# A change to a kernel

A Trainium2 kernel in raw Bass. Each change is traced through the code before it is run; then its result is given, and at the end why.

## The inputs

The reference program's inputs, by name, type and shape:

~~~text
x: float32 [4, 512, 128]
ctx_1024: float32 [4, 77, 128]
condB_tau: float32 [4]
fside_BxS2_0: float32 [4, 77]
condB_pt: float32 [4]
_lenS2: int32 [4]
L0_xcond_Wq: float32 [128, 128]
L0_xcond_bq: float32 [128]
L0_xcond_Wk: float32 [128, 128]
L0_xcond_bk: float32 [128]
L0_xcond_Wv: float32 [128, 128]
L0_xcond_bv: float32 [128]
L0_xcond_Wo: float32 [128, 128]
L0_xcond_bo: float32 [128]
L0_ffn_ln_gamma: float32 [128]
L0_ffn_ln_beta: float32 [128]
L0_ffn_Wr: float32 [8, 128]
L0_ffn_W12: float32 [8, 1024, 128]
L0_ffn_W3: float32 [8, 128, 512]
L1_xcond_Wq: float32 [128, 128]
L1_xcond_bq: float32 [128]
L1_xcond_Wk: float32 [128, 128]
L1_xcond_bk: float32 [128]
L1_xcond_Wv: float32 [128, 128]
L1_xcond_bv: float32 [128]
L1_xcond_Wo: float32 [128, 128]
L1_xcond_bo: float32 [128]
L1_ffn_w1: float32 [512, 128]
L1_ffn_conv_w: float32 [512, 1, 3]
L1_ffn_conv_b: float32 [512]
L1_ffn_w2: float32 [128, 512]
L2_xcond_W_a: float32 [128, 128]
L2_xcond_W_c: float32 [128, 256]
L2_ffn_Wqkv: float32 [6, 128, 3072]
L2_ffn_q_scale: float32 [6, 64]
L2_ffn_k_scale: float32 [6, 64]
L2_ffn_Wo: float32 [6, 1024, 128]
L2_ffn_ln_g: float32 [6, 128]
L2_ffn_ln_b: float32 [6, 128]
L2_ffn_W1: float32 [6, 128, 682]
L2_ffn_b1: float32 [6, 682]
L2_ffn_W2: float32 [6, 341, 128]
L2_ffn_b2: float32 [6, 128]
L3_xcond_Wq: float32 [128, 128]
L3_xcond_bq: float32 [128]
L3_xcond_Wk: float32 [128, 128]
L3_xcond_bk: float32 [128]
L3_xcond_Wv: float32 [128, 128]
L3_xcond_bv: float32 [128]
L3_xcond_Wo: float32 [128, 128]
L3_xcond_bo: float32 [128]
L3_ffn_Wg: float32 [8, 128]
L3_ffn_W1: float32 [8, 128, 512]
L3_ffn_b1: float32 [8, 512]
L3_ffn_W2: float32 [8, 512, 128]
L3_ffn_b2: float32 [8, 128]
~~~

## The kernel

This version passes the check below. Parts that the changes do not touch are left out, as marked.

~~~python
from contextlib import ExitStack
import numpy as np
import concourse.bass as bass
from concourse import mybir
F32 = mybir.dt.float32
BF16 = mybir.dt.bfloat16
I32 = mybir.dt.int32
U32 = mybir.dt.uint32
ALU = mybir.AluOpType
ACT = mybir.ActivationFunctionType
AX = mybir.AxisListType
B, S, D, L = 4, 512, 128, 77
NT = B * S // 128
H = 16
E = 8
DEPTH = 6
CAP0 = 640
CAP3 = 538
ROUND = float(3 << 22)
NEG = -1.0e30
ENGINES = ("tensor", "vector", "scalar", "gpsimd", "sync")
class Program:
    def __init__(self, nc, ctx):
        self.nc, self.ctx = nc, ctx
        self.queue = {e: [] for e in ENGINES}
        self.sems, self.count = {}, {}
        for e in ENGINES:
            self.semaphore(e)
    def semaphore(self, name):
        self.sems[name] = self.ctx.enter_context(self.nc.semaphore("s_" + name))
        self.count[name] = 0
    def step(self, engine, fn, after):
        self.count[engine] += 1
        self.queue[engine].append((fn, list(flat(after)), engine, 1))
        return (engine, self.count[engine])
    def pe(self, fn, *after):
        return self.step("tensor", fn, after)
    def dve(self, fn, *after):
        return self.step("vector", fn, after)
    def act(self, fn, *after):
        return self.step("scalar", fn, after)
    def pool(self, fn, *after):
        return self.step("gpsimd", fn, after)
    def load(self, group, out, in_, *after, engine="sync"):
        if group not in self.sems:
            self.semaphore(group)
        self.count[group] += 16
        self.queue[engine].append((lambda e: e.dma_start(out, in_), list(flat(after)), group, 16))
    def loaded(self, group):
        return (group, self.count[group])
    def barrier(self):
        now = [(e, self.count[e]) for e in ENGINES[:4]]
        for e in ENGINES:
            self.queue[e].append((None, now, None, 0))
        return now
    def emit(self, engine, eng):
        seen = {}
        for fn, after, sem, by in self.queue[engine]:
            for name, value in after:
                if seen.get(name, 0) < value:
                    eng.wait_ge(self.sems[name], value)
                    seen[name] = value
            if fn is not None:
                fn(eng).then_inc(self.sems[sem], by)
def flat(tokens):
    for t in tokens:
        if t is None:
            continue
        if isinstance(t, list):
            yield from flat(t)
        else:
            yield t
def matmuls(*group):
    def run(e):
        for out, lhsT, rhs, start, stop in group:
            last = e.matmul(out, lhsT, rhs, start=start, stop=stop, skip_group_check=True)
        return last
    return run
def transposes(*group):
    def run(e):
        for out, in_, ident in group:
            last = e.transpose(out, in_, ident)
        return last
    return run
def bc(ap, axis, n):
    ap = ap.unsqueeze(axis)
    shape = list(ap.shape)
    shape[axis] = n
    return ap.to_broadcast(shape)
def build(nc, d, kept, out, stages):
    ctx = ExitStack()
    with ctx:
        P = Program(nc, ctx)
        WORDS = 51600
        mem = ctx.enter_context(nc.sbuf_tensor("mem", [128, WORDS], F32))
        ps = ctx.enter_context(nc.psum_tensor("ps", [128, 8, 512], F32))
        at = [0]
        def words(n):
            a = at[0]
            at[0] += n
            assert at[0] <= WORDS, at[0]
            return mem[:, a:a + n]
        def view(ap, pat, **k):
            return ap.rearrange(pat, **k)
        def tile3(a, b):
            return view(words(a * b), "p (a b) -> p a b", a=a)
        def tile4(a, b, c):
            return view(words(a * b * c), "p (a b c) -> p a b c", a=a, b=b)
        X = tile3(NT, D)
        XN = tile3(NT, D)
        xT = tile3(B, 32 + S)
        ident = words(128)
# ... lines 113 to 132 left out
        st = tile3(NT, 6)
        mv = tile3(NT, 2)
        va, rs, rt = words(NT), words(NT), words(NT)
        xw = {}
        def xweights(n):
            xw[n] = {k: words(128) for k in ("Wq", "Wk", "Wv", "Wo", "bv", "bo")}
            xw[n].update({k: words(1) for k in ("bq", "bk")})
# ... lines 140 to 142 left out
        for _ in range(2):
# ... lines 144 to 157 left out
        free = {b: None for b in range(8)}
# ... lines 159 to 181 left out
        for t, n in ((w1T, "w1T"), (w2T, "w2T"), (cvw, "cvw"), (cvb, "cvb"), (Wa, "Wa"), (WcT, "WcT"), (lng, "lng"),
                     (lnb, "lnb"), (WrT, "WrT"), (WgT, "WgT")):
            P.load(g, t, d[n])
        def load_l2(i, *after):
            w, g = l2[i % 2], f"l2_{i}"
            P.load(g, w["Wqkv"], d["Wqkv"][i], *after)
            P.load(g, w["Wo"], d["L2Wo"][i])
            P.load(g, w["W1"], d["W1"][i])
            P.load(g, w["W2"][:, 0:2, :], d["W2"][i, 0:256, :].rearrange("(c p) n -> p c n", p=128))
            P.load(g, w["W2"][0:85, 2, :], d["W2"][i, 256:341, :])
            P.load(g, w["b1"], d["b1"][i])
            P.load(g, w["g"], d["ln_g"][i])
            P.load(g, w["b"], d["ln_b"][i])
            P.load(g, w["b2"][0:1], d["b2"][i])
            P.load(g, w["qs"], d["qks"][i].partition_broadcast(128))
# ... lines 197 to 219 left out
        P.barrier()
        def rsqrt(y, a, tmp, *after):
            yi, ai = y.bitcast(I32), a.bitcast(I32)
            t = P.dve(lambda e: e.tensor_scalar(yi, ai, 1, None, ALU.arith_shift_right), *after)
            t = P.dve(lambda e: e.tensor_scalar(yi, yi, -1.0, float(0x5F3759DF), ALU.mult, ALU.add), t)
            for _ in range(3):
                t = P.dve(lambda e: e.tensor_tensor(tmp, y, y, ALU.mult), t)
                t = P.dve(lambda e: e.scalar_tensor_tensor(tmp, tmp, -0.5, a, ALU.mult, ALU.mult), t)
                t = P.dve(lambda e: e.scalar_tensor_tensor(y, tmp, 1.5, y, ALU.add, ALU.mult), t)
            return t
        def layernorm(src, dst, *after, before_write=None):
            for i in range(NT):
                a = P.dve(lambda e, i=i: e.bn_stats(st[:, i, :], src[:, i, :]), *after)
            for i in range(NT):
                a = P.dve(lambda e, i=i: e.bn_aggr(mv[:, i, :], st[:, i, :]), a)
            a = P.dve(lambda e: e.tensor_scalar(va, mv[:, :, 1], 1e-5, None, ALU.add), a)
            a = rsqrt(rs, va, rt, a)
            return [P.dve(lambda e, i=i: e.tensor_scalar(dst[:, i, :], src[:, i, :], mv[:, i, 0:1], rs[:, i:i + 1],
                                                         ALU.subtract, ALU.mult), a, before_write) for i in range(NT)]
        def turn(src, ready, bank, evac):
            got = []
            for b in range(B):
                k = bank[b % len(bank)]
                t = P.pe(transposes(*[(ps[:, k, 128 * j:128 * j + 128], src[:, 4 * b + j, :], ident)
                                      for j in range(4)]), ready[4 * b:4 * b + 4], free[k])
                free[k] = evac(b, ps[:, k, :], t)
                got.append(free[k])
            return got
        def to_xT(b, p, t):
            return P.act(lambda e: e.activation(xT[:, b, 32:32 + S], p, ACT.Copy), t)
        def chunk(b):
            return xT[:, b, 32:32 + S]
        def tokens(i):
            return xT[:, i // 4, 32 + 128 * (i % 4):160 + 128 * (i % 4)]
        def add_rows(b, k, t):
            free[k] = P.dve(lambda e: e.tensor_tensor(X[:, 4 * b:4 * b + 4, :], X[:, 4 * b:4 * b + 4, :],
                                                      view(ps[:, k, :], "p (a c) -> p a c", a=4), ALU.add), t)
            return free[k]
        def xcond(n):
# ... lines 259 to 291 left out
            NU = 2 * NT
            scored, exped, attd, sub_done = {}, {}, {}, {}
            pb_free, pts_free, rc_free = [None, None], [None, None], [None, None]
            def score(u):
                i, hf, r = u // 2, u % 2, u % 2
                b = i // 4
                ms = []
                for j in range(2):
                    o = ps[:, 2 * r + j, 0:4 * L]
                    h0 = 8 * hf + 4 * j
                    ms += [(o, ones3[0:3, 0:128], view(dl3[0:3, b], "p h l -> p (h l)"), True, False),
                           (o, qT[:, b, 128 * (i % 4):128 * (i % 4) + 128],
                            view(kbd[:, b, h0:h0 + 4, :], "p h l -> p (h l)"), False, True)]
                scored[u] = P.pe(matmuls(*ms), q[b], kb[b], free[2 * r])
            def soft(u):
                r = u % 2
                sc = view(ps[:, 2 * r:2 * r + 2, 0:4 * L], "p a (h l) -> p a h l", h=4)
                m = view(mx[r], "p (a h) -> p a h", a=2)
                o = view(pb[r], "p (a h l) -> p a h l", a=2, h=4)
                t = P.dve(lambda e: e.tensor_reduce(m, sc, AX.X, ALU.max), scored[u])
                t = P.dve(lambda e: e.tensor_tensor(o, sc, bc(m, 3, L), ALU.subtract), t, pb_free[r])
                free[2 * r] = t
                exped[u] = P.act(lambda e: e.activation(pb[r], pb[r], ACT.Exp), t)
            def values(u):
# ... lines 316 to 335 left out
                if hf == 1:
                    z = i % 2
                    t = P.dve(lambda e: e.reciprocal(rc[z], av[:, z, :, 8]), t)
                    attd[i] = P.dve(lambda e: e.tensor_tensor(view(att[:, i, :], "p (h c) -> p h c", h=H),
                                                              av[:, z, :, 0:8], bc(rc[z], 2, 8), ALU.mult), t)
            def project(b):
                t = P.pe(transposes(*[(ps[:, 7, 128 * j:128 * j + 128], att[:, 4 * b + j, :], ident)
                                      for j in range(4)]), attd[4 * b + 3], free[7])
                t = P.act(lambda e: e.activation(oT, ps[:, 7, :], ACT.Copy), t)
                t = P.pe(matmuls(*[m for j in range(4) for m in (
                    (ps[:, 7, 128 * j:128 * j + 128], oT[:, 128 * j:128 * j + 128], w["Wo"], True, False),
                    (ps[:, 7, 128 * j:128 * j + 128], onesf[0:1, :], w["bo"][0:1], False, True))]), t)
                add_rows(b, 7, t)
# ... lines 349 to 357 left out
            free[6] = None
        def gates(probs, gate, k_major, cap, *after):
            m8, ix, ixf = tile3(NT, 8), tile3(NT, 8), tile3(2, NT)
            oh = tile4(2, NT, E)
# ... lines 362 to 400 left out
            return P.dve(lambda e: e.tensor_tensor(gate, kept[:, 0], kept[:, 1], ALU.add), t2)
        def softmax8(lg, probs, eps, *after):
            m, s = words(NT), words(NT)
            t = P.dve(lambda e: e.tensor_reduce(m, lg, AX.X, ALU.max), *after)
            t = P.dve(lambda e: e.tensor_tensor(probs, lg, bc(m, 2, E), ALU.subtract), t)
            t = P.act(lambda e: e.activation(probs, probs, ACT.Exp), t)
            t = P.dve(lambda e: e.tensor_reduce(s, probs, AX.X, ALU.add), t)
            if eps:
                t = P.dve(lambda e: e.tensor_scalar(s, s, eps, None, ALU.add), t)
            t = P.dve(lambda e: e.reciprocal(s, s), t)
            return P.dve(lambda e: e.tensor_tensor(probs, probs, bc(s, 2, E), ALU.mult), t)
        def router(wT, lg, xt, lo, hi):
            t = P.pe(matmuls(*[(ps[:, 2, E * i:E * i + E], tokens(i), wT, True, True) for i in range(NT)]), xt, small, free[2])
            free[2] = P.dve(lambda e: e.tensor_scalar(lg, view(ps[:, 2, 0:NT * E], "p (t e) -> p t e", e=E), lo, hi,
                                                      ALU.max, ALU.min), t)
            return free[2]
        def experts(up, ups, down, bias, ready):
            hT = [tile3(4, 512) for _ in range(2)]
            hfree = [None, None]
# ... lines 420 to 462 left out
            def affine(b, p, t):
                return P.act(lambda e: e.activation(chunk(b), p, ACT.Identity, bias=lnb, scale=lng), t, small)
# ... lines 465 to 468 left out
            def up(e, c, b, o, cell, hfree):
                r = cell % 3
                k = 2 * r
                t = P.pe(matmuls((ps[:, k, :], W12[:, e, 128 * c:128 * c + 128], chunk(b), True, True),
                                 (ps[:, k + 1, :], W12[:, e, 512 + 128 * c:640 + 128 * c], chunk(b), True, True)),
                         xt[b], wl, free[k], free[k + 1])
                a = P.act(lambda en: en.activation(sg[r], ps[:, k, :], ACT.Silu), t, sgf[r])
                m = P.dve(lambda en: en.tensor_tensor(o, ps[:, k + 1, :], sg[r], ALU.mult), a, hfree)
                sgf[r] = free[k] = free[k + 1] = m
                return m
# ... lines 479 to 494 left out
            def up(e, c, b, o, cell, hfree):
                k = cell % 6
                t = P.pe(matmuls((ps[:, k, :], W1[:, e, 128 * c:128 * c + 128], chunk(b), True, True)), xt[b], wl, free[k])
                free[k] = P.act(lambda en: en.activation(o, ps[:, k, :], ACT.Gelu, bias=b1[:, e, c:c + 1]), t, hfree)
                return free[k]
            experts(up, 1, W2, b2, (gt, gate))
            P.barrier()
        def load_moe0():
            at[0] = base
            W12 = tile3(E, 1024)
            W3 = tile4(E, 4, 128)
            for e in range(E):
                P.load("moe0", W12[:, e, :], d["W12T"][e])
                P.load("moe0", W3[:, e], d["W3T"][e])
        def load_moe3():
            at[0] = base
            W1 = tile3(E, 512)
            W2 = tile4(E, 4, 128)
            b1 = tile3(E, 4)
            b2 = tile3(E, 128)
            for e in range(E):
                P.load("moe3", W1[:, e, :], d["L3W1"][e])
                P.load("moe3", W2[:, e], d["L3W2"][e].rearrange("(c p) n -> p c n", p=128))
            P.load("moe3", b1, d["L3b1"])
            P.load("moe3", b2[0:1], d["L3b2"])
        def l1_ffn():
# ... lines 521 to 546 left out
            w2d = P.dve(lambda e: e.tensor_scalar(view(wq2, "p c n -> p (c n)"), wt, 1.0, None, ALU.min), a)
            def scales(src, *after):
                o = amax if len(src.shape) == 3 else view(amax, "p (b t) -> p b t", b=B)
                t = P.dve(lambda e: e.tensor_reduce(o, src, AX.X, ALU.max, apply_absolute_value=True), *after)
                t = P.dve(lambda e: e.tensor_scalar(amax, amax, 1e-5, None, ALU.max), t)
                t1 = P.dve(lambda e: e.tensor_scalar(inv, amax, 1.0 / 127, None, ALU.mult), t)
                t = P.dve(lambda e: e.reciprocal(sc1, amax), t)
                return P.dve(lambda e: e.tensor_scalar(sc1, sc1, 127.0, None, ALU.mult), t), t1
# ... lines 555 to 567 left out
            def back(b):
                out = []
                for j in range(4):
                    i = 4 * b + j
                    k = 4 + i % 2
                    t = P.pe(transposes(*[(ps[:, k, 128 * c:128 * c + 128], y[:, c, b, 128 * j:128 * j + 128], ident)
                                          for c in range(4)]), [silu[(b, c)] for c in range(4)], free[k])
                    free[k] = P.act(lambda e, i=i, k=k: e.activation(hs[:, i // 4, i % 4, :], ps[:, k, :], ACT.Copy), t)
                    out.append(free[k])
                hsd[b] = out
# ... lines 578 to 650 left out
            def score(i):
                b, k = i // 4, i % 2
                t = P.pe(matmuls((ps[:, k, 0:L], zT[:, b, 128 * (i % 4):128 * (i % 4) + 128], ctxT[:, b, :], True, True)),
                         z[b], free[k])
                s = sb[k]
                t = P.dve(lambda e: e.tensor_tensor(s, ps[:, k, 0:L], keep[:, b, :], ALU.mult), t, t1, sf[k])
                free[k] = t
                t = P.dve(lambda e: e.tensor_tensor(s, s, neg[:, b, :], ALU.add), t, t2)
                t = P.dve(lambda e: e.tensor_reduce(mx[:, i:i + 1], s, AX.X, ALU.max, negate=True), t)
                t = P.act(lambda e: e.activation(s, s, ACT.Exp, bias=mx[:, i:i + 1], accum_out=sm[:, i:i + 1]), t)
                t = P.dve(lambda e: e.reciprocal(sm[:, i:i + 1], sm[:, i:i + 1]), t)
                ex[i] = P.dve(lambda e: e.scalar_tensor_tensor(s, s, sm[:, i:i + 1], gs[:, b, :], ALU.mult, ALU.mult), t, gd)
            def tp(i):
                b, k = i // 4, 2 + i % 2
                t = P.pe(transposes((ps[0:L, k, 0:128], sb[i % 2], ident)), ex[i], free[k])
                sf[i % 2] = t
                j = i % 4
                o = pT[b % 2][0:L, 128 * j:128 * j + 128]
                free[k] = P.act(lambda e: e.activation(o, ps[0:L, k, 0:128], ACT.Copy), t, pTf[b % 2] if j == 0 else None)
                turned[i] = free[k]
# ... lines 671 to 693 left out
        def shift():
            c = P.pool(lambda e: e.tensor_copy(XN[:, :, 0:64], X[:, :, 0:64]))
            done = []
            for g in range(2):
                xs = view(X[:, 8 * g:8 * g + 8, 64:128], "p (b t) c -> p b t c", b=2)
                o = view(ps[:, g, :], "p (b t c) -> p b t c", b=2, t=4)
                t = P.pe(matmuls((ps[:, g, :], shiftm, X[:, 8 * g:8 * g + 8, 64:128], True, False),
                                 (o[:, :, 1:4, :], carrym, xs[:, :, 0:3, :], False, True)), free[g])
                free[g] = P.act(lambda e, g=g: e.activation(XN[:, 8 * g:8 * g + 8, 64:128],
                                                            view(ps[:, g, :], "p (t c) -> p t c", t=8), ACT.Copy), t)
                done += [[free[g], c]] * 8
            return done
        def attention(l, m):
            w, wl = l2[l % 2], P.loaded(f"l2_{l}")
            Qbd, kT, T1, T2, SQ, PB, PT, VW, oT, CT, SN = (m[k] for k in (
                "Qbd", "kT", "T1", "T2", "SQ", "PB", "PT", "VW", "oT", "CT", "SN"))
            ss, sr, stmp, mxs, sms = m["ss"], m["sr"], m["stmp"], m["mxs"], m["sms"]
            sh = shift()
            xt = turn(XN, sh, (6, 7), to_xT)
            tab = []
            for k in range(2):
                tab.append(P.pool(lambda e, k=k: e.tensor_tensor(CT[:, :, k, :], rotc[:, :, k, :], bc(w["qs"][:, k, :], 1, 4),
                                                                 ALU.mult), wl))
                for a in range(2):
                    tab.append(P.pool(lambda e, k=k, a=a: e.tensor_tensor(
                        SN[:, :, k, 32 * a:32 * a + 32], rots[:, :, k, 32 * a:32 * a + 32],
                        bc(w["qs"][:, k, 32 - 32 * a:64 - 32 * a], 1, 4), ALU.mult), wl))
            T1f, T2f, SQf = [None, None], None, None
            Qf, Kf = [None, None], [None, None]
            qd, kd = {}, {}
            cnt = [0]
            def half(u, bb, k):
                nonlocal T2f, SQf
                bp, t4 = u // 4, u % 4
                b = 2 * bp + bb
                r = cnt[0] % 2
                cnt[0] += 1
                xcols = xT[:, b, 32 + 128 * t4:160 + 128 * t4]
                t1, t2, sq = T1[r], T2, SQ
                h3 = lambda z: view(z, "p (h c) -> p h c", c=64)
                for j in range(2):
                    hh = slice(8 * j, 8 * j + 8)
                    p = P.pe(matmuls((ps[:, j, :], xcols, w["Wqkv"][:, 1024 * k + 512 * j:1024 * k + 512 * j + 512],
                                      True, True)), xt[b], wl, free[j])
                    src = h3(ps[:, j, :])
                    s1 = P.act(lambda e, j=j: e.activation(sq[:, 512 * j:512 * j + 512], ps[:, j, :], ACT.Square), p, SQf)
                    a1 = P.dve(lambda e, hh=hh, src=src: e.tensor_tensor(h3(t1)[:, hh], src, bc(CT[:, t4, k, :], 1, 8),
                                                                         ALU.mult), s1, tab, T1f[r])
                    for a in range(2):
                        a2 = P.dve(lambda e, a=a, hh=hh, src=src: e.tensor_tensor(
                            h3(t2)[:, hh, 32 * a:32 * a + 32], src[:, :, 32 - 32 * a:64 - 32 * a],
                            bc(SN[:, t4, k, 32 * a:32 * a + 32], 1, 8), ALU.mult), s1, T2f)
                    free[j] = a2
                ad = P.pool(lambda e: e.tensor_tensor(t1, t1, t2, ALU.add), a1, a2)
                T2f = ad
                sd = P.dve(lambda e: e.tensor_reduce(ss[r], h3(sq), AX.X, ALU.add), s1, m["ssf"][r])
                SQf = sd
                sd = P.dve(lambda e: e.tensor_scalar(ss[r], ss[r], 1e-24, None, ALU.max), sd)
                sd = rsqrt(sr[r], ss[r], stmp[r], sd)
                nm = P.dve(lambda e: e.tensor_tensor(h3(t1), h3(t1), bc(sr[r], 2, 64), ALU.mult), sd, ad)
                m["ssf"][r] = nm
                ur = u % 2
                out = []
                for j in range(2):
                    x = P.pe(transposes(*[(ps[:, 2, 128 * c:128 * c + 128],
                                           t1[:, 128 * (4 * j + c):128 * (4 * j + c) + 128], ident) for c in range(4)]),
                             nm, free[2])
                    if j == 1:
                        T1f[r] = x
                    if k == 0:
                        pv = view(ps[:, 2, :], "p (c w q) -> p c w q", c=4, w=4)
                        e1 = P.act(lambda e, j=j: e.activation(Qbd[ur][0:64, bb, 4 * j:4 * j + 4, :, 0, :], pv[0:64], ACT.Copy),
                                   x, Qf[ur])
                        e2 = P.act(lambda e, j=j: e.activation(Qbd[ur][64:128, bb, 4 * j:4 * j + 4, :, 1, :], pv[64:128], ACT.Copy),
                                   x, Qf[ur])
                        free[2] = e2
                        out += [e1, e2]
                    else:
                        pv = view(ps[:, 2, :], "p (c q) -> p c q", c=4)
                        free[2] = P.act(lambda e, j=j: e.activation(kT[ur][:, bb, 4 * j:4 * j + 4, 32:160], pv, ACT.Copy),
                                        x, Kf[ur])
                        out.append(free[2])
                if k == 1:
                    if t4 == 0:
                        cp = P.pool(lambda e: e.memset(kT[ur][:, bb, :, 0:32], 0.0), Kf[ur])
                    else:
                        cp = P.pool(lambda e: e.tensor_copy(kT[ur][:, bb, :, 0:32], kT[1 - ur][:, bb, :, 128:160]),
                                    kd[(u - 1, bb)], Kf[ur])
                    kd[(u, bb)] = out + [cp]
                else:
                    qd[(u, bb)] = out
            soft, VWf, PBf, PTf, oTf = {}, [None, None], [None, None], None, None
            vd, unit_out, xvd, xVf, xV = {}, {}, {}, [None, None], m["xV"]
            def scores(g):
                u, wp = g // 2, g % 2
                ur, r = u % 2, g % 2
                sub = []
                for bb in range(2):
                    k = 3 + bb
                    first_w = 1 if (u % 4 == 0 and wp == 0) else 0
                    ms = [(ps[:, k, :], identb, maskb[:, first_w, :], True, False)]
                    for wi in range(2):
                        wl_ = 2 * wp + wi
                        for c in range(8):
                            ms.append((ps[64 * wi:64 * wi + 64, k, 64 * c:64 * c + 64],
                                       view(Qbd[ur][:, bb, c, wl_], "p h q -> p (h q)"),
                                       kT[ur][:, bb, c, 32 * wl_:32 * wl_ + 64], False, c == 7))
                    t = P.pe(matmuls(*ms), qd[(u, bb)], kd[(u, bb)], free[k])
                    if wp == 1 and bb == 1:
                        Qf[ur], Kf[ur] = t, t
                    s = view(ps[:, k, :], "p (c j) -> p c j", c=8)
                    mxv = mxs[r][:, 8 * bb:8 * bb + 8]
                    t = P.dve(lambda e, s=s, mxv=mxv: e.tensor_reduce(mxv, s, AX.X, ALU.max), t, m["mxf"][r])
                    t = P.dve(lambda e, s=s, mxv=mxv, bb=bb: e.tensor_tensor(PB[r][:, :, bb, :], s, bc(mxv, 2, 64), ALU.subtract),
                              t, PBf[r])
                    free[k] = t
                    sub.append(t)
                fl = view(PB[r], "p c b j -> p (c b j)")
                f3 = view(PB[r], "p c b j -> p (c b) j")
                t = P.act(lambda e: e.activation(fl, fl, ACT.Exp), sub)
                t = P.dve(lambda e: e.tensor_reduce(sms[r], f3, AX.X, ALU.add), t)
                t = P.dve(lambda e: e.reciprocal(sms[r], sms[r]), t)
                soft[g] = P.pool(lambda e: e.tensor_tensor(f3, f3, bc(sms[r], 2, 64), ALU.mult), t)
                m["mxf"][r] = soft[g]
            def window_values(g, wi):
                u, wp = g // 2, g % 2
                r = g % 2
                out = []
                for j in range(2):
                    t = P.pe(matmuls((ps[:, 6, :], view(xV[u % 2][:, 2 * wp + wi], "p b k -> p (b k)"),
                                      w["Wqkv"][:, 2048 + 512 * j:2560 + 512 * j], True, True)), xvd[u], wl, free[6])
                    o = VW[r][:, wi, 512 * j:512 * j + 512]
                    if j == 0:
                        free[6] = P.act(lambda e, o=o: e.activation(o, ps[:, 6, :], ACT.Copy), t, VWf[r])
                    else:
                        free[6] = P.dve(lambda e, o=o: e.tensor_copy(o, ps[:, 6, :]), t, VWf[r])
                    out.append(free[6])
                xVf[u % 2] = t
                vd.setdefault(g, []).extend(out)
            def window_tokens(u):
                bp, t4 = u // 4, u % 4
                xvd[u] = [P.pool(lambda e, bb=bb, kh=kh: e.tensor_copy(
                    xV[u % 2][:, :, bb, 32 * kh:32 * kh + 32],
                    view(xT[:, 2 * bp + bb, 128 * t4 + 32 * kh:128 * t4 + 32 * kh + 128], "p (w k) -> p w k", w=4)),
                    xt, xVf[u % 2]) for bb in range(2) for kh in range(2)]
            def turn_p(g):
                nonlocal PTf
                r = g % 2
                out = []
                for j in range(2):
                    t = P.pe(transposes(*[(ps[:, 5, 128 * c:128 * c + 128],
                                           view(PB[r][:, 4 * j + c], "p b j -> p (b j)"), ident) for c in range(4)]),
                             soft[g], free[5])
                    if j == 1:
                        PBf[r] = t
                    o = view(PT[:, 4 * j:4 * j + 4, :], "p c q -> p (c q)")
                    free[5] = P.act(lambda e, o=o: e.activation(o, ps[:, 5, :], ACT.Copy), t, PTf)
                    out.append(free[5])
                return out
            def weigh(g, bb, ptd):
                nonlocal PTf
                u, wp = g // 2, g % 2
                r = g % 2
                ms = []
                h = slice(64 * bb, 64 * bb + 64)
                for c in range(8):
                    for hp in range(2):
                        for wi in range(2):
                            ms.append((ps[64 * hp:64 * hp + 64, 7, 64 * c + 32 * wi:64 * c + 32 * wi + 32],
                                       VW[r][h, wi, 128 * c + 64 * hp:128 * c + 64 * hp + 64],
                                       PT[h, c, 64 * wi + 32 * hp:64 * wi + 32 * hp + 32], True, True))
                t = P.pe(matmuls(*ms), ptd, vd[g], free[7])
                if bb == 1:
                    PTf = VWf[r] = t
                o = oT[:, :, bb, 64 * wp:64 * wp + 64]
                free[7] = P.act(lambda e: e.activation(o, view(ps[:, 7, :], "p (c q) -> p c q", c=8), ACT.Copy), t,
                                oTf if wp == 0 else None)
                unit_out.setdefault(u, []).append(free[7])
            def project(u):
                nonlocal oTf
                bp, t4 = u // 4, u % 4
                ms = []
                for bb in range(2):
                    ms += [(ps[:, 6, 128 * bb:128 * bb + 128], oT[:, c, bb, :], w["Wo"][:, c, :], c == 0, c == 7)
                           for c in range(8)]
                t = P.pe(matmuls(*ms), unit_out[u], wl, free[6])
                oTf = t
                xv = view(X, "p (b t) c -> p b t c", t=4)[:, 2 * bp:2 * bp + 2, t4, :]
                free[6] = P.dve(lambda e: e.tensor_tensor(xv, xv, view(ps[:, 6, 0:256], "p (b c) -> p b c", b=2), ALU.add), t)
            for bb in range(2):
                for k in range(2):
                    half(0, bb, k)
            window_tokens(0)
            for g in range(17):
                u = g // 2
                if g % 2 == 0 and u + 1 < 8:
                    window_tokens(u + 1)
                if g < 16:
                    scores(g)
                    if u + 1 < 8:
                        half(u + 1, g % 2, 0)
                    window_values(g, 0)
                if g >= 1:
                    ptd = turn_p(g - 1)
                if g < 16:
                    window_values(g, 1)
                if g >= 1:
                    weigh(g - 1, 0, ptd)
                if g < 16 and u + 1 < 8:
                    half(u + 1, g % 2, 1)
                if g >= 1:
                    weigh(g - 1, 1, ptd)
                    if g % 2 == 0:
                        project(g // 2 - 1)
            P.barrier()
        def feed(l, m):
            w = l2[l % 2]
            sh = shift()
            ln = layernorm(XN, XN, sh)
            def affine(b, p, t):
                return P.act(lambda e: e.activation(chunk(b), p, ACT.Identity, bias=w["b"], scale=w["g"]), t)
            xt = turn(XN, ln, (6, 7), affine)
            hT, gl = m["hT"], m["gl"]
            hf, glf = [None, None], [None] * 3
            hid = {}
            n = 0
            def y(b):
                k = 6 + b % 2
                ms = []
                for j in range(4):
                    o = ps[:, k, 128 * j:128 * j + 128]
                    for c, rows in enumerate((128, 128, 85)):
                        ms.append((o, hT[b % 2][0:rows, c, 128 * j:128 * j + 128], w["W2"][0:rows, c, :], c == 0, False))
                    ms.append((o, onesf[0:1, :], w["b2"][0:1], False, True))
                t = P.pe(matmuls(*ms), hid[b], free[k])
                hf[b % 2] = t
                add_rows(b, k, t)
            for b in range(B + 1):
                if b < B:
                    toks = []
                    for c, rows in enumerate((128, 128, 85)):
                        r = n % 3
                        n += 1
                        k = 2 * r
                        p1, p2 = ps[0:rows, k, :], ps[0:rows, k + 1, :]
                        t = P.pe(matmuls((p2, w["W1"][:, 341 + 128 * c:341 + 128 * c + rows], chunk(b), True, True),
                                         (p1, w["W1"][:, 128 * c:128 * c + rows], chunk(b), True, True)),
                                 xt[b], free[k], free[k + 1])
                        a = P.act(lambda e, c=c, r=r, rows=rows, p2=p2: e.activation(
                            gl[r][0:rows], p2, ACT.Gelu, bias=w["b1"][0:rows, 3 + c:4 + c]), t, glf[r])
                        o = hT[b % 2][0:rows, c, :]
                        s = P.dve(lambda e, c=c, r=r, rows=rows, p1=p1, o=o: e.scalar_tensor_tensor(
                            o, p1, w["b1"][0:rows, c:c + 1], gl[r][0:rows], ALU.add, ALU.mult), a, hf[b % 2])
                        glf[r] = free[k] = free[k + 1] = s
                        toks.append(s)
                    hid[b] = toks
                if b >= 1:
                    y(b - 1)
            return P.barrier()
        def l2_ffn():
            at[0] = base5
            m = dict(
                Qbd=[view(words(2 * 8 * 4 * 64), "p (b c w h q) -> p b c w h q", b=2, c=8, w=4, h=2) for _ in range(2)],
                kT=[tile4(2, 8, 160) for _ in range(2)], T1=[words(1024) for _ in range(2)], T2=words(1024),
                SQ=words(1024), PB=[tile4(8, 2, 64) for _ in range(2)], PT=tile3(8, 128),
                VW=[tile3(2, 1024) for _ in range(2)], oT=tile4(8, 2, 128), CT=tile4(4, 2, 64), SN=tile4(4, 2, 64),
                ss=[words(H) for _ in range(2)], sr=[words(H) for _ in range(2)], stmp=[words(H) for _ in range(2)],
                mxs=[words(16) for _ in range(2)], sms=[words(16) for _ in range(2)],
                xV=[tile3(4, 128) for _ in range(2)], ssf=[None, None], mxf=[None, None])
            m["xV"] = [view(z, "p w (b k) -> p w b k", b=2) for z in m["xV"]]
            end = at[0]
            keep = view(mem[:, base5:base5 + 2 * 4096], "p (r n) -> p r n", r=2)
            at[0] = base5 + 2 * 4096
            m["hT"] = [tile3(3, 512) for _ in range(2)]
            m["gl"] = [words(512) for _ in range(3)]
            at[0] = end
            P.pool(lambda e: e.memset(keep, 0.0), P.loaded("xw0"), P.loaded("xw1"), small)
            P.barrier()
            rows = kept.rearrange("(t p) d -> p t d", p=128)
            P.load("kept", rows, X)
            layernorm(X, X, before_write=P.loaded("kept"))
            P.barrier()
            for l in range(DEPTH):
# ... lines 977 to 1008 left out
        def _(e):
            P.emit("sync", e)
        @block.gpsimd
        def _(e):
            P.emit("gpsimd", e)
        @block.scalar
        def _(e):
            P.emit("scalar", e)
        @block.tensor
        def _(e):
            P.emit("tensor", e)
        @block.vector
        def _(e):
            P.emit("vector", e)
def constants():
    n, dh = S, 64
    half = np.arange(0, dh, 2, dtype=np.float32)
# ... lines 1026 to 1042 left out
        ident=np.eye(128, dtype=np.float32), lower=(p[:, None] < p[None, :]).astype(np.float32),
# ... lines 1044 to 1085 left out
def declare(nc, arrays):
    d = {k: nc.dram_tensor("in_" + k, v.shape, mybir.dt.from_np(v.dtype), kind="ExternalInput").ap()
         for k, v in arrays.items()}
    kept = nc.dram_tensor("kept", (B * S, D), F32, kind="Internal").ap()
    out = nc.dram_tensor("out_x", (B * S, D), F32, kind="ExternalOutput").ap()
    return d, kept, out
def kernel(**inputs):
    import concourse.bacc as bacc
    from concourse.bass_utils import run_bass_kernel_spmd
    arrays = layout({k: np.asarray(v) for k, v in inputs.items()})
    nc = bacc.Bacc("TRN2", target_bir_lowering=False, num_devices=1)
    build(nc, *declare(nc, arrays), range(8))
    r = run_bass_kernel_spmd(nc, [{"in_" + k: v for k, v in arrays.items()}], core_ids=[0])
    return r.results[0]["out_x"].reshape(B, S, D)
~~~

## The check

Each version is built for the chip and then run in the instruction-level simulator with its race detector on. The run must end, and the outputs must be finite and agree with the reference within bounds. A version can fail by a data race, a semaphore race, a deadlock, NaN or inf, wrong values, a read of memory that it has not written, or a refusal by the build. The simulator fills memory that was never written with NaN and refuses most reads of bytes that still belong to an earlier tile. The race detector takes semaphore waits and drains, with what follows from them, as order. Queue order serves between TensorE's matmuls and transposes, except in the row-tile case below; on another engine it does not order a compute instruction's write after an earlier compute instruction's read, whatever the distance. It also counts as data races, when nothing orders them, two engines on one PSUM bank and 32-partition quadrant, reads included; two matmuls from different row tiles of one tiling mode into one bank and quadrant; and two Pool instructions in which different Q7 cores both read or both write the same 16 partitions, the cores being counted from each operand's start partition. A wait on an engine's compute instruction covers its earlier compute instructions. Most reads of SBUF or PSUM bytes last written under another tensor's name are refused, padding included.

## Change 1, to the kernel above

~~~diff
--- before.py
+++ after.py
@@ -228,14 +228,20 @@
                 t = P.dve(lambda e: e.scalar_tensor_tensor(y, tmp, 1.5, y, ALU.add, ALU.mult), t)
             return t
         def layernorm(src, dst, *after, before_write=None):
-            for i in range(NT):
-                a = P.dve(lambda e, i=i: e.bn_stats(st[:, i, :], src[:, i, :]), *after)
-            for i in range(NT):
-                a = P.dve(lambda e, i=i: e.bn_aggr(mv[:, i, :], st[:, i, :]), a)
-            a = P.dve(lambda e: e.tensor_scalar(va, mv[:, :, 1], 1e-5, None, ALU.add), a)
-            a = rsqrt(rs, va, rt, a)
-            return [P.dve(lambda e, i=i: e.tensor_scalar(dst[:, i, :], src[:, i, :], mv[:, i, 0:1], rs[:, i:i + 1],
-                                                         ALU.subtract, ALU.mult), a, before_write) for i in range(NT)]
+            out = []
+            for b in range(B):
+                g = range(4 * b, 4 * b + 4)
+                c = slice(4 * b, 4 * b + 4)
+                for i in g:
+                    ready = [z[i] if isinstance(z, list) and len(z) == NT else z for z in after]
+                    a = P.dve(lambda e, i=i: e.bn_stats(st[:, i, :], src[:, i, :]), ready)
+                for i in g:
+                    a = P.dve(lambda e, i=i: e.bn_aggr(mv[:, i, :], st[:, i, :]), a)
+                a = P.dve(lambda e, c=c: e.tensor_scalar(va[:, c], mv[:, c, 1], 1e-5, None, ALU.add), a)
+                a = rsqrt(rs[:, c], va[:, c], rt[:, c], a)
+                out += [P.dve(lambda e, i=i: e.tensor_scalar(dst[:, i, :], src[:, i, :], mv[:, i, 0:1], rs[:, i:i + 1],
+                                                             ALU.subtract, ALU.mult), a, before_write) for i in g]
+            return out
         def turn(src, ready, bank, evac):
             got = []
             for b in range(B):
@@ -718,63 +724,68 @@
                     tab.append(P.pool(lambda e, k=k, a=a: e.tensor_tensor(
                         SN[:, :, k, 32 * a:32 * a + 32], rots[:, :, k, 32 * a:32 * a + 32],
                         bc(w["qs"][:, k, 32 - 32 * a:64 - 32 * a], 1, 4), ALU.mult), wl))
-            T1f, T2f, SQf = [None, None], None, None
+            T2f, SQf = None, None
+            xn = view(XN, "p t d -> p (t d)")
+            T1 = [T1, [xn[:, 0:1024], xn[:, 1024:2048]]]
+            T1f = [[None, None], [xt, xt]]
             Qf, Kf = [None, None], [None, None]
-            qd, kd = {}, {}
-            cnt = [0]
-            def half(u, bb, k):
+            qd, kd, normed = {}, {}, {}
+            turns = [0]
+            h3 = lambda z: view(z, "p (h c) -> p h c", c=64)
+            def rotate(u, bb):
                 nonlocal T2f, SQf
                 bp, t4 = u // 4, u % 4
                 b = 2 * bp + bb
-                r = cnt[0] % 2
-                cnt[0] += 1
+                z = turns[0] % 2
+                turns[0] += 1
                 xcols = xT[:, b, 32 + 128 * t4:160 + 128 * t4]
-                t1, t2, sq = T1[r], T2, SQ
-                h3 = lambda z: view(z, "p (h c) -> p h c", c=64)
-                for j in range(2):
-                    hh = slice(8 * j, 8 * j + 8)
-                    p = P.pe(matmuls((ps[:, j, :], xcols, w["Wqkv"][:, 1024 * k + 512 * j:1024 * k + 512 * j + 512],
-                                      True, True)), xt[b], wl, free[j])
-                    src = h3(ps[:, j, :])
-                    s1 = P.act(lambda e, j=j: e.activation(sq[:, 512 * j:512 * j + 512], ps[:, j, :], ACT.Square), p, SQf)
-                    a1 = P.dve(lambda e, hh=hh, src=src: e.tensor_tensor(h3(t1)[:, hh], src, bc(CT[:, t4, k, :], 1, 8),
-                                                                         ALU.mult), s1, tab, T1f[r])
-                    for a in range(2):
-                        a2 = P.dve(lambda e, a=a, hh=hh, src=src: e.tensor_tensor(
-                            h3(t2)[:, hh, 32 * a:32 * a + 32], src[:, :, 32 - 32 * a:64 - 32 * a],
-                            bc(SN[:, t4, k, 32 * a:32 * a + 32], 1, 8), ALU.mult), s1, T2f)
-                    free[j] = a2
-                ad = P.pool(lambda e: e.tensor_tensor(t1, t1, t2, ALU.add), a1, a2)
-                T2f = ad
-                sd = P.dve(lambda e: e.tensor_reduce(ss[r], h3(sq), AX.X, ALU.add), s1, m["ssf"][r])
-                SQf = sd
-                sd = P.dve(lambda e: e.tensor_scalar(ss[r], ss[r], 1e-24, None, ALU.max), sd)
-                sd = rsqrt(sr[r], ss[r], stmp[r], sd)
-                nm = P.dve(lambda e: e.tensor_tensor(h3(t1), h3(t1), bc(sr[r], 2, 64), ALU.mult), sd, ad)
-                m["ssf"][r] = nm
+                sums, added = [], []
+                for k in range(2):
+                    t1 = T1[z][k]
+                    for j in range(2):
+                        hh = slice(8 * j, 8 * j + 8)
+                        p = P.pe(matmuls((ps[:, j, :], xcols, w["Wqkv"][:, 1024 * k + 512 * j:1024 * k + 512 * j + 512],
+                                          True, True)), xt[b], wl, free[j])
+                        src = h3(ps[:, j, :])
+                        s1 = P.act(lambda e, j=j: e.activation(SQ[:, 512 * j:512 * j + 512], ps[:, j, :], ACT.Square), p, SQf)
+                        a1 = P.dve(lambda e, hh=hh, src=src, k=k, t1=t1: e.tensor_tensor(
+                            h3(t1)[:, hh], src, bc(CT[:, t4, k, :], 1, 8), ALU.mult), s1, tab, T1f[z][k])
+                        for a in range(2):
+                            a2 = P.dve(lambda e, a=a, hh=hh, src=src, k=k: e.tensor_tensor(
+                                h3(T2)[:, hh, 32 * a:32 * a + 32], src[:, :, 32 - 32 * a:64 - 32 * a],
+                                bc(SN[:, t4, k, 32 * a:32 * a + 32], 1, 8), ALU.mult), s1, T2f)
+                        free[j] = a2
+                    T2f = P.pool(lambda e, t1=t1: e.tensor_tensor(t1, t1, T2, ALU.add), a1, a2)
+                    added.append(T2f)
+                    SQf = P.dve(lambda e, k=k: e.tensor_reduce(ss[z][:, H * k:H * k + H], h3(SQ), AX.X, ALU.add), s1, m["ssf"][z])
+                sd = P.dve(lambda e: e.tensor_scalar(ss[z], ss[z], 1e-24, None, ALU.max), SQf)
+                sd = rsqrt(sr[z], ss[z], stmp[z], sd)
+                normed[(u, bb)] = z, [P.dve(lambda e, k=k: e.tensor_tensor(
+                    h3(T1[z][k]), h3(T1[z][k]), bc(sr[z][:, H * k:H * k + H], 2, 64), ALU.mult), sd, added[k]) for k in range(2)]
+                m["ssf"][z] = normed[(u, bb)][1][1]
+            def by_feature(u, bb, k):
+                z, nm = normed[(u, bb)]
                 ur = u % 2
                 out = []
                 for j in range(2):
                     x = P.pe(transposes(*[(ps[:, 2, 128 * c:128 * c + 128],
-                                           t1[:, 128 * (4 * j + c):128 * (4 * j + c) + 128], ident) for c in range(4)]),
-                             nm, free[2])
+                                           T1[z][k][:, 128 * (4 * j + c):128 * (4 * j + c) + 128], ident) for c in range(4)]),
+                             nm[k], free[2])
                     if j == 1:
-                        T1f[r] = x
+                        T1f[z][k] = x
                     if k == 0:
                         pv = view(ps[:, 2, :], "p (c w q) -> p c w q", c=4, w=4)
-                        e1 = P.act(lambda e, j=j: e.activation(Qbd[ur][0:64, bb, 4 * j:4 * j + 4, :, 0, :], pv[0:64], ACT.Copy),
-                                   x, Qf[ur])
-                        e2 = P.act(lambda e, j=j: e.activation(Qbd[ur][64:128, bb, 4 * j:4 * j + 4, :, 1, :], pv[64:128], ACT.Copy),
-                                   x, Qf[ur])
-                        free[2] = e2
-                        out += [e1, e2]
+                        for hp in range(2):
+                            q = slice(64 * hp, 64 * hp + 64)
+                            free[2] = P.act(lambda e, j=j, hp=hp, q=q, pv=pv: e.activation(
+                                Qbd[ur][q, bb, 4 * j:4 * j + 4, :, hp, :], pv[q], ACT.Copy), x, Qf[ur])
                     else:
                         pv = view(ps[:, 2, :], "p (c q) -> p c q", c=4)
-                        free[2] = P.act(lambda e, j=j: e.activation(kT[ur][:, bb, 4 * j:4 * j + 4, 32:160], pv, ACT.Copy),
+                        free[2] = P.act(lambda e, j=j, pv=pv: e.activation(kT[ur][:, bb, 4 * j:4 * j + 4, 32:160], pv, ACT.Copy),
                                         x, Kf[ur])
-                        out.append(free[2])
+                    out.append(free[2])
                 if k == 1:
-                    if t4 == 0:
+                    if u % 4 == 0:
                         cp = P.pool(lambda e: e.memset(kT[ur][:, bb, :, 0:32], 0.0), Kf[ur])
                     else:
                         cp = P.pool(lambda e: e.tensor_copy(kT[ur][:, bb, :, 0:32], kT[1 - ur][:, bb, :, 128:160]),
@@ -809,47 +820,37 @@
                     free[k] = t
                     sub.append(t)
                 fl = view(PB[r], "p c b j -> p (c b j)")
+                m["exp"] = P.act(lambda e: e.activation(fl, fl, ACT.Exp), sub)
+            def normalise(g):
+                r = g % 2
                 f3 = view(PB[r], "p c b j -> p (c b) j")
-                t = P.act(lambda e: e.activation(fl, fl, ACT.Exp), sub)
-                t = P.dve(lambda e: e.tensor_reduce(sms[r], f3, AX.X, ALU.add), t)
+                t = P.dve(lambda e: e.tensor_reduce(sms[r], f3, AX.X, ALU.add), m["exp"])
                 t = P.dve(lambda e: e.reciprocal(sms[r], sms[r]), t)
                 soft[g] = P.pool(lambda e: e.tensor_tensor(f3, f3, bc(sms[r], 2, 64), ALU.mult), t)
                 m["mxf"][r] = soft[g]
-            def window_values(g, wi):
+            def window_values(g, wi, j):
                 u, wp = g // 2, g % 2
                 r = g % 2
-                out = []
-                for j in range(2):
-                    t = P.pe(matmuls((ps[:, 6, :], view(xV[u % 2][:, 2 * wp + wi], "p b k -> p (b k)"),
-                                      w["Wqkv"][:, 2048 + 512 * j:2560 + 512 * j], True, True)), xvd[u], wl, free[6])
-                    o = VW[r][:, wi, 512 * j:512 * j + 512]
-                    if j == 0:
-                        free[6] = P.act(lambda e, o=o: e.activation(o, ps[:, 6, :], ACT.Copy), t, VWf[r])
-                    else:
-                        free[6] = P.dve(lambda e, o=o: e.tensor_copy(o, ps[:, 6, :]), t, VWf[r])
-                    out.append(free[6])
+                t = P.pe(matmuls((ps[:, 6, :], view(xV[u % 2][:, 2 * wp + wi], "p b k -> p (b k)"),
+                                  w["Wqkv"][:, 2048 + 512 * j:2560 + 512 * j], True, True)), xvd[u], wl, free[6])
+                free[6] = P.act(lambda e: e.activation(VW[r][:, wi, 512 * j:512 * j + 512], ps[:, 6, :], ACT.Copy), t, VWf[r])
                 xVf[u % 2] = t
-                vd.setdefault(g, []).extend(out)
+                vd.setdefault(g, []).append(free[6])
             def window_tokens(u):
                 bp, t4 = u // 4, u % 4
                 xvd[u] = [P.pool(lambda e, bb=bb, kh=kh: e.tensor_copy(
                     xV[u % 2][:, :, bb, 32 * kh:32 * kh + 32],
                     view(xT[:, 2 * bp + bb, 128 * t4 + 32 * kh:128 * t4 + 32 * kh + 128], "p (w k) -> p w k", w=4)),
                     xt, xVf[u % 2]) for bb in range(2) for kh in range(2)]
-            def turn_p(g):
-                nonlocal PTf
+            def turn_p(g, j):
                 r = g % 2
-                out = []
-                for j in range(2):
-                    t = P.pe(transposes(*[(ps[:, 5, 128 * c:128 * c + 128],
-                                           view(PB[r][:, 4 * j + c], "p b j -> p (b j)"), ident) for c in range(4)]),
-                             soft[g], free[5])
-                    if j == 1:
-                        PBf[r] = t
-                    o = view(PT[:, 4 * j:4 * j + 4, :], "p c q -> p (c q)")
-                    free[5] = P.act(lambda e, o=o: e.activation(o, ps[:, 5, :], ACT.Copy), t, PTf)
-                    out.append(free[5])
-                return out
+                t = P.pe(transposes(*[(ps[:, 5, 128 * c:128 * c + 128],
+                                       view(PB[r][:, 4 * j + c], "p b j -> p (b j)"), ident) for c in range(4)]),
+                         soft[g], free[5])
+                PBf[r] = t
+                free[5] = P.act(lambda e: e.activation(view(PT[:, 4 * j:4 * j + 4, :], "p c q -> p (c q)"), ps[:, 5, :],
+                                                       ACT.Copy), t, PTf)
+                return free[5]
             def weigh(g, bb, ptd):
                 nonlocal PTf
                 u, wp = g // 2, g % 2
@@ -881,30 +882,43 @@
                 xv = view(X, "p (b t) c -> p b t c", t=4)[:, 2 * bp:2 * bp + 2, t4, :]
                 free[6] = P.dve(lambda e: e.tensor_tensor(xv, xv, view(ps[:, 6, 0:256], "p (b c) -> p b c", b=2), ALU.add), t)
             for bb in range(2):
+                rotate(0, bb)
+            window_tokens(0)
+            for bb in range(2):
                 for k in range(2):
-                    half(0, bb, k)
-            window_tokens(0)
+                    by_feature(0, bb, k)
             for g in range(17):
                 u = g // 2
-                if g % 2 == 0 and u + 1 < 8:
-                    window_tokens(u + 1)
-                if g < 16:
+                this, ahead, last = g < 16, u + 1 < 8, g >= 1
+                if this:
                     scores(g)
-                    if u + 1 < 8:
-                        half(u + 1, g % 2, 0)
-                    window_values(g, 0)
-                if g >= 1:
-                    ptd = turn_p(g - 1)
-                if g < 16:
-                    window_values(g, 1)
-                if g >= 1:
+                if ahead:
+                    if g % 2 == 0:
+                        window_tokens(u + 1)
+                    rotate(u + 1, g % 2)
+                if this:
+                    normalise(g)
+                    window_values(g, 0, 0)
+                if last:
+                    ptd = [turn_p(g - 1, 0)]
+                if this:
+                    window_values(g, 0, 1)
+                if last:
+                    ptd.append(turn_p(g - 1, 1))
+                if this:
+                    window_values(g, 1, 0)
+                if last:
                     weigh(g - 1, 0, ptd)
-                if g < 16 and u + 1 < 8:
-                    half(u + 1, g % 2, 1)
-                if g >= 1:
+                if this:
+                    window_values(g, 1, 1)
+                if ahead:
+                    by_feature(u + 1, g % 2, 0)
+                if last:
                     weigh(g - 1, 1, ptd)
-                    if g % 2 == 0:
-                        project(g // 2 - 1)
+                if ahead:
+                    by_feature(u + 1, g % 2, 1)
+                if last and g % 2 == 0:
+                    project(g // 2 - 1)
             P.barrier()
         def feed(l, m):
             w = l2[l % 2]
@@ -957,7 +971,8 @@
                 kT=[tile4(2, 8, 160) for _ in range(2)], T1=[words(1024) for _ in range(2)], T2=words(1024),
                 SQ=words(1024), PB=[tile4(8, 2, 64) for _ in range(2)], PT=tile3(8, 128),
                 VW=[tile3(2, 1024) for _ in range(2)], oT=tile4(8, 2, 128), CT=tile4(4, 2, 64), SN=tile4(4, 2, 64),
-                ss=[words(H) for _ in range(2)], sr=[words(H) for _ in range(2)], stmp=[words(H) for _ in range(2)],
+                ss=[words(2 * H) for _ in range(2)], sr=[words(2 * H) for _ in range(2)],
+                stmp=[words(2 * H) for _ in range(2)],
                 mxs=[words(16) for _ in range(2)], sms=[words(16) for _ in range(2)],
                 xV=[tile3(4, 128) for _ in range(2)], ssf=[None, None], mxf=[None, None])
             m["xV"] = [view(z, "p w (b k) -> p w b k", b=2) for z in m["xV"]]
~~~

### Trace

1. Hunks in order.
 - `layernorm`: statistics and writes go per group of four tiles; `st`, `mv`, `va`, `rs`, `rt` are used in column slices; a 16-long `after` list is indexed per tile.
 - `half` becomes `rotate(u, bb)` (banks 0 and 1, `SQ`, `T2`, `ss`, `sr`, `T1`) and `by_feature(u, bb, k)` (bank 2, `Qbd`, `kT`). `T1` gains a second pair lying in `XN`.
 - `scores` keeps the `Exp`; `normalise(g)` takes the sum, reciprocal and Pool multiply.
 - `window_values` and `turn_p` take `j`; both bank 6 evacuations into `VW` are on ScalarE.
 - The main loop is reordered.
 - `ss`, `sr`, `stmp` go from 16 to 32 words, two each.

2. `layernorm`, group b=0. `bn_stats` for i=0..3 waits on `ready`; the first `bn_aggr` waits on the last `bn_stats`, which covers the three before it. The others chain, then `va[:, 0:4]`, then `rsqrt` on [128,4] slices, each step waiting on the one before. The four writes wait on `a`. Group 1 uses columns 4..7 and group 3 uses 12..15, so no slice is shared between groups.

3. Does per-tile waiting lose an order in `feed`? `shift` returns `done += [[free[g], c]] * 8` twice, so 16 entries. Tiles 0..7 wait on the g=0 ScalarE copy and on the Pool copy `c`; tiles 8..15 wait on the g=1 copy. The in-place writes to `XN` tiles 0..3 may overlap in time with the g=1 copy into tiles 8..15, which are different bytes. The g=1 matmul reads `X`, and `add_rows` writes `X` only after a later PE matmul; PE completes in program order by the Trainium skill's TensorE page. `c`, which reads all of `X`, was waited on by the first `bn_stats`. `turn` takes `ready[4 * b:4 * b + 4]`, still 16 tokens in tile order. The barrier token has four entries, so it stays whole. Callers in left-out code cannot be traced.

4. `XN` as scratch. Who last touches it before `rotate(0, 1)` (z=1) writes it? `shift` writes it, `turn` reads it on PE, and `to_xT` on ScalarE waits on that PE instruction and yields `xt`. `T1f = [[None, None], [xt, xt]]`, and `a1` waits on `T1f[z][k]`, so all four batches are read first. It is written by `a1` (j=0 columns 0:512, j=1 512:1024) before Pool reads it. Both halves belong to `mem`, so the name is unchanged. The next writer of `XN` is `feed`'s `shift`, after `P.barrier()`. Closed.

5. Reuse of `T1`. Call order: rotate(0,0) z=0, rotate(0,1) z=1, by_feature for unit 0, then g=0 rotate(1,0) z=0, g=1 rotate(1,1) z=1, ..., g=13 rotate(7,1) z=1. Before rotate(1,0), by_feature(0,0,0) and (0,0,1) have set `T1f[0][0]` and `T1f[0][1]`. At g=2 rotate(2,0) finds the tokens of by_feature(1,0,·) from g=0. `normed[(u, bb)]` carries its `z`, so the right pair is transposed.

6. `SQ` and `T2` are still single. For k=0 both Squares wait on `SQf`; the reduction waits on `s1` and becomes the new `SQf`, on which k=1's Squares wait. `a2` waits on `T2f`, which is the previous Pool add; that add waits on `a1, a2`, whose last instances cover j=0 on the same engine. Does `a2` need `tab`? The `a1` before it in the same queue has already waited on `tab`.

7. Banks 0 and 1: PE waits `free[j]`, Square reads, and `a1` and `a2` wait on `s1`, so ScalarE and VectorE do not read one bank together. `free[j] = a2` follows both reads.

8. `ss[z]`: k=0 writes columns 0:16, k=1 writes 16:32, both waiting on `m["ssf"][z]`, the k=1 normalising multiply of the previous use, which covers the k=0 one and the old `rsqrt`. The in-place max waits on `SQf`, the second reduction, covering the first. `rsqrt` runs on [128,32] and `stmp[z]` has the same 32 words. Each `nm` waits on `sd` and `added[k]`.

9. Late-bound lambdas: `t1`, `k`, `src`, `hh`, `hp`, `q` and `pv` are defaults; `z`, `t4`, `sd` and `xcols` are fixed within one call. Nothing reads a rebound value.

10. `by_feature`: bank 2 goes PE, then one or two ScalarE copies, then `free[2]`. `out` now holds only the last copy per j. Is hp=0 lost? It is earlier on ScalarE, and a wait on hp=1 covers it. `Qf[ur]` and `Kf[ur]` for unit u+1 come from scores(2u-1), issued one iteration before by_feature(u+1,0,·) at g=2u.

11. `kT` carry: Pool for unit u reads `kT[1 - ur][..., 128:160]`, and by_feature(u+1,bb,1) later overwrites those bytes from ScalarE. scores(2u) waits on both `kd[(u, 0)]` and `kd[(u, 1)]`, which contain that Pool copy. The transposes of by_feature(u+1, ·, 1) are later on PE and ScalarE waits on `x`. The order holds for bb=0 and bb=1.

12. `normalise(g)` runs after `scores(g)` has set `m["exp"]` and before another `scores`. `sms[r]` is rewritten after the exp, which follows `sub`, which follows `m["mxf"][r]`, the Pool read of two groups ago. `PB[r]` waits on `PBf[r]`; for g=2 that is turn_p(0,1), issued at g=1.

13. `VW[r]` at g=2 waits on `VWf[0]`, set by weigh(0,1) at g=1. `PT` at g=2 waits on `PTf` from that same weigh. `ptd` holds both halves' tokens before `weigh(g - 1, 0, ptd)`. `vd[g]` collects four ScalarE tokens. The removed VectorE copy takes no unique wait with it.

14. `window_tokens(u + 1)` moves below `scores(g)`. It waits on `xVf[(u + 1) % 2]`, last set at g=2u-1, and feeds g=2u+2. `project` now follows by_feature; at g=2 it needs `unit_out[0]`, completed by weigh(1,1) just above. `oTf` is set before weigh(2,0) at g=3. Bank 6 alternates through `free[6]` with ScalarE or VectorE.

15. Row tiles: `weigh` bb=0 and bb=1 contract over different partition halves into bank 7, and the second waits on `free[7]`. Last trips: at g=14 and 15 `ahead` is false; at g=16 only turn_p(15), weigh(15) and project(7) run.

16. Deadlock: every `after` names a token of an already queued instruction, so no cycle can arise. Space: growth is 6·16 = 96 words; the base is in left-out lines. The `hT` and `gl` area ends at base5+12800, inside `Qbd` and `kT` (13312 words), away from the grown tiles.

17. Weighing: no fault was found. The riskiest new access is VectorE writing the rotated query and key into `XN` while `turn` may still be reading it; `T1f = [[None, None], [xt, xt]]`, waited on by `a1`, closes it. The remaining doubt lies in unseen `layernorm` callers and the unseen space total. The forecast is a pass.

Verdict before the run: it passes the check (chance of passing: 90 in 100).

### Result

The version passed the check.

## Why change 1 passed

A near version read memory that it had not written, or went out of bounds:

~~~text
RuntimeError: Attempt to read data for sbuf tensor mem (id: 6) accessed memory that's uninitialized
~~~

From that version to this one:

~~~diff
--- before.py
+++ after.py
@@ -238,5 +238,5 @@
                 for i in g:
                     a = P.dve(lambda e, i=i: e.bn_aggr(mv[:, i, :], st[:, i, :]), a)
-                a = P.dve(lambda e: e.tensor_scalar(va[:, c], mv[:, c, 1], 1e-5, None, ALU.add), a)
+                a = P.dve(lambda e, c=c: e.tensor_scalar(va[:, c], mv[:, c, 1], 1e-5, None, ALU.add), a)
                 a = rsqrt(rs[:, c], va[:, c], rt[:, c], a)
                 out += [P.dve(lambda e, i=i: e.tensor_scalar(dst[:, i, :], src[:, i, :], mv[:, i, 0:1], rs[:, i:i + 1],
~~~

The case turns on a rule of the code: `step` queues `fn`, and `emit` calls `fn(eng)` only after `build` has run its loops, so a lambda sees a loop variable's last value unless a default binds it. The new `layernorm` sets `c = slice(4 * b, 4 * b + 4)` for each of four groups. In the passing version `lambda e, c=c:` fixes the slice for the `va` instruction.

In the near version that lambda lacked `c=c`. At emission `c` is `slice(12, 16)` for every group, so the first group's add would read `mv[:, 12:16, 1]`, which no `bn_aggr` has yet written in the first `layernorm`, and `va[:, 0:4]` would stay unwritten. The message, a read of uninitialized `mem`, fits; it names no instruction, so that pair is likely rather than shown. The next line, `rsqrt(rs[:, c], va[:, c], rt[:, c], a)`, slices at the call and needs no default.

The other large risk, `XN` reused as the second `T1` pair, is held by `T1f = [[None, None], [xt, xt]]`, on which `a1` waits. The simulator's pass settles nothing about a chip.

The trace in hindsight. The forecast was right. Step 9 covers the right class, late-bound lambdas, but lists only names of `rotate` and `by_feature`; step 2 takes the slice `va[:, 0:4]` for group 0 without quoting `c=c`, the line that makes it so.
Step 9 is right about the defaults but false in calling `sd` fixed within one call: `rotate` assigns it twice, which is harmless because no lambda reads it.
Step 3 is false in "`c`, which reads all of `X`": the Pool copy reads only `X[:, :, 0:64]`, and columns 64:128 are read by the two PE matmuls of `shift`; its conclusion stands.
Step 16 is sound: 96 words of growth, and 8192 + 3072 + 1536 = 12800 words against 8192 + 5120 = 13312.
Steps 3, 16 and 17 leave doubts over unseen `layernorm` callers and the space total; the pass settles both for this build and check.

To carry over. When a loop is split into groups around deferred lambdas, check each lambda for every name the loop rebinds, slices included, and separate operands sliced at the call from those sliced at emission.
